# A change to a kernel

A Trainium2 kernel in raw Bass. Each change is traced through the code before it is run; then its result is given, and at the end why.

## The kernel

This version passes the check below. Parts that the changes do not touch are left out, as marked.

~~~python
import concourse.bass as bass
from concourse import mybir
from contextlib import ExitStack
def gated_attention_moe(nc, x, ctx_in, g_xattn, g_ffn, router_w, experts_bias, w1, w3, w2, sw1, sw3, sw2, out):
    fp32 = mybir.dt.float32
    bf16 = mybir.dt.bfloat16
    i32 = mybir.dt.int32
    ALU = mybir.AluOpType
    ACT = mybir.ActivationFunctionType
    X = mybir.AxisListType.X
    P = 128
    B, S, D = x.shape
    NH = 16
    HD = D // NH
    E, _, H = w1.shape
    HC = H // P
    K = 2
    T = 8
    CHUNK = T * P
    CHUNKS = B * S // CHUNK
    TOKEN_WORDS = CHUNK * D
    SCALE = float(HD) ** -0.5
    EPS = 1e-5
    NEG = -1e30
    ROUTED = K * T + E - 1
    HEAD = 3
    TAIL = ROUTED - HEAD
    BLOCKS = ROUTED + T
    FIRST = T + HEAD
    CAND = E * T
    SPARE = E - 1
    REGION = (CAND + SPARE) * P
    XR, YR = 6, 4
    XSLOTS = [len(range(j, ROUTED, XR)) for j in range(XR)]
    SLOTS = [len(range(j, ROUTED, YR)) for j in range(YR)]
    TURN, DOWN = 2, 3
    AHEAD = 2
    FETCH = 5
    LEAD = 12
    GATHERED = 7
    WIDTH = [(NH - g) * HD for g in range(NH)]
    START = [T * sum(WIDTH[:g]) for g in range(NH)]
    PAIRS = T * sum(WIDTH)
    POOL_DIAGS = [g for g in range(NH) if g in (1, 3, 5, 7, 9, 11, 13, 15)]
    DVE_DIAGS = [g for g in range(NH) if g not in POOL_DIAGS]
    PV_COST = 1.2
    QK_AFTER = 2
    def diagonal(g):
        return T * WIDTH[g] / 960 + .06
    FINISH = [("att", "dve", 1, 1.2), ("x1", "dve", 2, 1.3), ("ln2a", "dve", 3, 2.2), ("ln2b0", "act", 6, 0),
              ("ln2b1", "act", 7, 0), ("turn0", "pe", 7, .5), ("turned0", "act", 7, 0), ("turn1", "pe", 8, .5),
              ("turned1", "act", 8, 0), ("logit", "pe", 9, .3), ("top1", "dve", 10, 1.7), ("top2", "dve", 11, 1.7),
              ("rank", "pe", 12, .5), ("pos", "dve", 13, 1.9), ("seq", "pe", 14, .1), ("hit", "dve", 15, .5),
              ("table", "pe", 16, .1), ("tab", "dve", 17, .2)]
    ATTEND = [(("score", g), diagonal(g), 0) for g in DVE_DIAGS + POOL_DIAGS]
    ATTEND += [((name, half), 1.15, 0) for name in ("max", "sub") for half in range(2)]
    ATTEND += [("exp", 0, 0), ("ln1a", 2.2, 0), (("sum", 0), 1.4, 0), (("sum", 1), 1.4, 0)]
    for g in range(NH):
        ATTEND += [(("pv", g), diagonal(g), PV_COST * diagonal(g))]
        if QK_AFTER <= g < QK_AFTER + len(DVE_DIAGS):
            early = DVE_DIAGS[g - QK_AFTER]
            ATTEND += [(("qk", early), diagonal(early), 0)]
    NEXT = ["ln1a"] + [("qk", g) for g in DVE_DIAGS]
    FINISH_DVE = [name for name, engine, _, _ in FINISH if engine == "dve"] + ["share"]
    FINISH_PE = [name for name, engine, _, _ in FINISH if engine == "pe"]
    ATTEND_UNITS = [name for name, _, _ in ATTEND if name != "exp"]
    COMBINE = [(("comb", t), 1.1) for t in range(0, T, 2)]
    def places(blocks, lead, finishes, attends, nexts, combines):
        blocks = [("", 0, 0)] * lead + blocks
        steps = len(blocks) + DOWN if blocks else 1
        at = {}
        spare_dve = [.35 * (lead <= k < len(blocks)) + .27 * (0 <= k - DOWN < len(blocks) and blocks[k - DOWN][0] == "s")
                     for k in range(steps)]
        spare_pe = [.86 * (lead <= k < len(blocks)) + .22 * (lead <= k - TURN < len(blocks)) + .43 * (lead <= k - DOWN < len(blocks)) +
                    .11 * is_routed(blocks, k + AHEAD) for k in range(steps)]
        for name, engine, turn, cost in FINISH if finishes else []:
            turn = min(turn, steps - 1)
            at[name] = turn
            if engine == "dve":
                spare_dve[turn] += cost
            elif engine == "pe":
                spare_pe[turn] += cost
        for n, (name, cost) in enumerate(COMBINE if combines else []):
            at[name] = min(TAIL + GATHERED + 2 * n, steps - 1)
            spare_dve[at[name]] += cost
        if attends:
            for pace in range(100, 10000, 5):
                k, place, dve, pe = 0, {}, 0.0, 0.0
                units = [u for u in ATTEND if nexts or u[0] not in NEXT]
                for name, cd, cp in units:
                    first = place["ln1a"] + 4 if name[0] == "qk" else at["ln2b1"] if name == "ln1a" and finishes else 0
                    while k < min(first, steps - 1) or max(dve + spare_dve[k] + cd / 2, pe + spare_pe[k] + cp / 2) > pace / 100:
                        dve = max(dve + spare_dve[k] - pace / 100, 0.0)
                        pe = max(pe + spare_pe[k] - pace / 100, 0.0)
                        k += 1
                        if k >= steps:
                            break
                    if k >= steps:
                        break
                    place[name] = k
                    dve += cd
                    pe += cp
                if len(place) == len(units):
                    break
            at.update(place)
            if nexts:
                at["ln1b0"] = min(at["ln1a"] + 2, steps - 1)
                at["ln1b1"] = min(at["ln1a"] + 3, steps - 1)
        if finishes:
            at["dexp"] = max(at["exp"], at["top2"]) if attends else at["pos"]
            at["share"] = max(at["dexp"] + 1, at["pos"]) if steps > 1 else 0
        return at
    def blocks_of(m, full=True):
        tail = [("r", 2, r) for r in range(HEAD, ROUTED)] if full else []
        head = ROUTED if m == CHUNKS else HEAD
        return tail + [("s", 1, t) for t in range(T)] + [("r", 1, r) for r in range(head)]
    def is_routed(blocks, k):
        return 0 <= k < len(blocks) and blocks[k][0] == "r"
    def copies(blocks, k):
        return 0 <= k - TURN < len(blocks) or is_routed(blocks, k + AHEAD)
    def copies_of(blocks):
        return sum(copies(blocks, k) for k in range(-AHEAD, len(blocks) + TURN))
    class Step:
        def __init__(self, i, h):
            self.i, self.h = i, h
            self.m = 2 * i + h
            m = self.m
            self.fixed = isinstance(m, int)
            early = self.fixed and m < 2
            self.attends = not self.fixed or m < CHUNKS
            self.blocks = [] if self.fixed and m in (-1, 0, CHUNKS + 1) else blocks_of(m if self.fixed else 2, not early)
            self.steps = len(self.blocks) + DOWN if self.blocks else 1
            self.combines = not early
            self.finishes = not self.fixed or 1 <= m <= CHUNKS
            self.nexts = not self.fixed or m < CHUNKS - 1
            self.lead = LEAD if self.fixed and m == 1 else 0
            self.at = places(self.blocks, self.lead, self.finishes, self.attends, self.nexts,
                             self.combines and not (self.fixed and m > CHUNKS))
            self.norm1 = 0 if self.fixed and m < 0 else 2 * m + 1
            self.buf1 = 0 if self.fixed and m < 0 else 1
            self.norm2 = 2 * m if self.attends else 2 * m - 1
            self.buf2 = 0 if self.attends else 1
            self.n0 = 0 if early else FIRST + (m - 2) * BLOCKS
            self.r0 = 0 if early else HEAD + (m - 2) * ROUTED
            self.s0 = 0 if early else (m - 1) * T
            self.c0 = 0 if early else copies_of(blocks_of(1, False)) + (m - 2) * copies_of(blocks_of(2))
        def units(self, k, names):
            return [u for u in names if self.at.get(u) == k]
        def chunk(self, back):
            return self.m - back
        def parity(self, back):
            return (self.h - back) % 2
        def order(self, back):
            return self.i + (self.h - back - self.parity(back)) // 2
        def copies_through(self, k):
            return self.c0 + sum(copies(self.blocks, j) for j in range(-AHEAD, k + 1))
        def routed_before(self, k):
            return self.r0 + sum(b[0] == "r" for b in self.blocks[:k])
        def shared_before(self, k):
            return self.s0 + sum(b[0] == "s" for b in self.blocks[:k])
    def need(eng, sem, count):
        if not isinstance(count, int) or count > 0:
            eng.wait_ge(sem, count)
    x_f = x.rearrange("b s d -> (b s d)")
    c_f = ctx_in.rearrange("b s d -> (b s d)")
    o_f = out.rearrange("b s d -> (b s d)")
    rows_in = nc.dram_tensor("rows_in", [2 * REGION, D], fp32, kind="Internal").ap()
    rows_out = nc.dram_tensor("rows_out", [2 * REGION, D], fp32, kind="Internal").ap()
    def tokens(flat, at):
        return flat[bass.ds(at, TOKEN_WORDS)].rearrange("(p t d) -> p t d", p=P, t=T)
    stack = ExitStack()
    with stack:
        def sb(name, shape, dt=fp32):
            return stack.enter_context(nc.sbuf_tensor(name, shape, dt))
        def pb(name, shape):
            return stack.enter_context(nc.psum_tensor(name, shape, fp32))
        def sem(name):
            return stack.enter_context(nc.semaphore(name))
        w13 = sb("w13", [P, E + 1, 2 * H])
        w2s = sb("w2s", [P, E + 1, HC * D])
        rw = sb("rw", [E, D])
        rwT = sb("rwT", [P, E])
        bias = sb("bias", [P, E])
        rev = sb("rev", [P, E])
        region = sb("region", [P, 2, E])
        ident = sb("ident", [P, P])
        below = sb("below", [P, P], bf16)
        ones = sb("ones", [P, P], bf16)
        mhalf = sb("mhalf", [P, T])
        eps = sb("eps", [P, T])
        zero = sb("zero", [P, K * T])
        pause = sb("pause", [P, 1])
        pause2 = sb("pause2", [P, 1])
        pause3 = sb("pause3", [P, 1])
        hold = sb("hold", [P, 1])
        num = sb("num", [P, ROUTED])
        owner = sb("owner", [P, E])
        fills = sb("fills", [P, 1])
        cand = sb("cand", [P, 2], bf16)
        candf = sb("candf", [P, 2])
        empty = sb("empty", [P, D])
        gate = sb("gate", [P, 2])
        tg = sb("tg", [P, 2])
        xt = sb("xt", [P, 2, T, D])
        ct = sb("ct", [P, 2, T, D])
        stats = sb("stats", [P, T, 6])
        mv = sb("mv", [P, T, 2])
        ve = sb("ve", [P, T])
        nmean = sb("nmean", [P, T])
        rstd = sb("rstd", [P, 2, T])
        shift = sb("shift", [P, 2, T])
        minus = sb("minus", [P, T])
        xn1 = sb("xn1", [P, T, D])
        prod = sb("prod", [P, PAIRS])
        pv = sb("pv", [P, PAIRS])
        sc = sb("sc", [P, T, NH, NH])
        ex = sb("ex", [P, T, NH, NH])
        mx = sb("mx", [P, T, NH])
        sm = sb("sm", [P, T, NH])
        rs = sb("rs", [P, T, NH])
        att = sb("att", [P, T, D])
        x1 = sb("x1", [P, 2, T, D])
        xn2 = sb("xn2", [P, T, D])
        xnT = sb("xnT", [P, T, P])
        lg = sb("lg", [P, T, E])
        lg2 = sb("lg2", [P, T, E])
# ... lines 227 to 262 left out
        LOGIT = ps_l[:, 0:T * E].rearrange("p (t e) -> p t e", t=T)
        RANK = ps_l[:, T * E:2 * T * E].rearrange("p (t e) -> p t e", t=T)
        COUNT = ps_l[:, 2 * T * E:2 * T * E + E]
        SEQ = ps_l[:, 2 * T * E + E:2 * T * E + E + 1]
        TABLE = ps_l[0:1, 256:256 + 2 * ROUTED]
        names = ("small w cst ident0 ident gates tanh rwt rwtc fill in0 in1 stats mv ve rstd nm shift xn qkp qkd pause pause2 "
                 "score mx sub exp sum rs pv o att x1 xnt xntc logit route d dexp cw mask rank pos posi used "
                 "seqp hit tabp tab sc0 sc1 gu sil eo et y xt turned yev sh part comb out hold pause3").split()
        s = {n: sem("s_" + n) for n in names}
# ... lines 272 to 276 left out
        def diag(buf, g):
            return buf[:, START[g]:START[g] + T * WIDTH[g]]
        def tiled(ap, n):
            return ap.rearrange("p (t w) -> p t w", t=n)
        def paired(ap):
            return ap.rearrange("p (t q d) -> p t q d", t=T, d=HD)
        def by_head(ap):
            return ap.rearrange("p t (q d) -> p t q d", d=HD)
        block = stack.enter_context(nc.Block())
        @block.sync
        def _(sp):
            def load(at, h):
                sp.dma_start(xt[:, h], tokens(x_f, at)).then_inc(s_in[h], 16)
                sp.dma_start(ct[:, h], tokens(c_f, at)).then_inc(s_in[h], 16)
            load(0, 0)
            sp.dma_start(rw[:], router_w).then_inc(s["small"], 16)
# ... lines 293 to 309 left out
            def known(*counts):
                return [c if isinstance(c, int) else sp.to_reg(c) for c in counts]
            def step(st, more):
                blocks = st.blocks
                rows = {}
                def fetch(k):
# ... lines 316 to 319 left out
                    made, scattered, turned = known(chunk + 1 if st.fixed else 1, 16 * K * T * (st.order(back) + 1),
                                                    ROUTED * chunk + (r - XR + 1 if r >= XR else 0) + 1)
                    if r == 0 and st.fixed:
                        sp.wait_ge(s["tab"], made)
                    row = sp.value_load(table[0:1, par, r:r + 1], min_val=0, max_val=CAND + SPARE - 1)
# ... lines 325 to 328 left out
                def store(k):
# ... lines 330 to 336 left out
                    if r == 0:
                        need(sp, s["comb"], combined)
                    if r == ROUTED - 1 and not st.fixed:
                        sp.wait_ge(s["tab"], made_next)
                    sp.dma_start(rows_out[bass.ds(row, P), :], yr[:, j]).then_inc(s_ys[par][j], 16)
                for k in range(FETCH):
                    if k < len(blocks):
                        fetch(k)
                for k in range(st.steps):
                    if k == (0 if st.lead else 3) and more:
                        at = (st.m + 1) * TOKEN_WORDS
                        done, = known(st.m)
                        sp.wait_ge(s["x1"], done)
                        load(at, st.parity(1))
                    if k + FETCH < len(blocks):
                        fetch(k + FETCH)
                    if 0 <= k - DOWN < len(blocks):
                        store(k - DOWN)
            step(Step(0, 1), True)
# ... lines 356 to 362 left out
        def _(pool):
# ... lines 364 to 383 left out
            nc.gpsimd.affine_select(out=ident[:], in_=ident[:], compare_op=ALU.not_equal, fill=1.0, base=0,
                                    pattern=[[-1, P]], channel_multiplier=1).then_inc(s["ident"], 1)
            nc.gpsimd.affine_select(out=below[:], in_=below[:], compare_op=ALU.is_ge, fill=0.0, base=-1,
                                    pattern=[[1, P]], channel_multiplier=-1).then_inc(s["ident"], 1)
            nc.gpsimd.affine_select(out=owner[:], in_=owner[:], compare_op=ALU.is_ge, fill=0.0, base=0,
                                    pattern=[[-T, E]], channel_multiplier=1).then_inc(s["ident"], 1)
            pool.wait_ge(s["ident"], 3)
            nc.gpsimd.affine_select(out=owner[:], in_=owner[:], compare_op=ALU.is_ge, fill=0.0, base=T - 1,
                                    pattern=[[T, E]], channel_multiplier=-1).then_inc(s["ident"], 1)
            pool.wait_ge(s["cst"], 11)
            def inv_std(n, buf):
                pool.wait_ge(s["mv"], T * (n + 1))
                need(pool, s["shift"], n)
                need(pool, s["xn"], T * (n - 1))
                nc.gpsimd.tensor_tensor(ve[:], mv[:, :, 1], eps[:], ALU.add).then_inc(s["ve"], 1)
                nc.gpsimd.tensor_tensor(nmean[:], mv[:, :, 0], minus[:], ALU.mult).then_inc(s["nm"], 1)
                pool.wait_ge(s["ve"], n + 1)
                nc.gpsimd.tensor_tensor(rstd[:, buf], ve[:], mhalf[:], ALU.pow).then_inc(s["rstd"], 1)
                pool.wait_ge(s["nm"], n + 1)
                pool.wait_ge(s["rstd"], n + 1)
                nc.gpsimd.tensor_tensor(shift[:, buf], nmean[:], rstd[:, buf], ALU.mult).then_inc(s["shift"], 1)
            def products(st, diags):
                m = st.m
                if diags[0] == POOL_DIAGS[0]:
                    pool.wait_ge(s["xn"], T * (2 * m if not st.fixed or m > 0 else 1))
                    need(pool, s["score"], NH * m)
                for g in diags:
                    nc.gpsimd.tensor_tensor(tiled(diag(prod, g), T), xn1[:, :, g * HD:],
                                            ct[:, st.h, :, 0:WIDTH[g]], ALU.mult).then_inc(s["qkp"], 1)
            def scatter(st):
                par, c = st.parity(1), st.chunk(1)
                if st.fixed and c == 0:
                    pool.wait_ge(s["fill"], 32)
                pool.wait_ge(s["pos"], c + 1)
                pool.wait_ge(s["comb"], T * (c - 1) + 1) if not isinstance(c, int) or c > 0 else None
                pool.wait_ge(s["xt"], ROUTED * (c - 1) + 1) if not isinstance(c, int) or c > 0 else None
                nc.gpsimd.tensor_tensor(idx[:, par], pos[:], zeroi[:], ALU.add).then_inc(s["posi"], 1)
                pool.wait_ge(s["posi"], c + 1)
                nc.gpsimd.tensor_tensor(pause[:], zero[:, 0:1], zero[:, 1:2], ALU.add).then_inc(s["pause"], 1)
                for k in range(K):
                    for t in range(T):
                        pool.indirect_dma_start(
                            rows_in, bass.IndirectOffsetOnAxis(ap=idx[:, par, k * T + t:k * T + t + 1], axis=0),
                            xn2[:, t], None).then_inc(s_sc[par], 16)
            def gather(st):
                par, c = st.parity(2), st.chunk(2)
                pool.wait_ge(s["out"], 16 * (c + 1))
                for j in range(YR):
                    pool.wait_ge(s_ys[par][j], 16 * SLOTS[j] * (st.order(2) + 1))
                if st.fixed:
                    pool.wait_ge(s["pause2"], c)
                nc.gpsimd.tensor_tensor(pause2[:], zero[:, 0:1], zero[:, 1:2], ALU.add).then_inc(s["pause2"], 1)
                for t in range(T):
                    for k, dst in ((0, ya), (1, yb)):
                        pool.indirect_dma_start(
                            dst[:, t], None, rows_out,
                            bass.IndirectOffsetOnAxis(ap=idx[:, par, k * T + t:k * T + t + 1], axis=0))\
                            .then_inc(s_ga[t], 16)
            def step(st):
                if st.attends:
                    products(st, POOL_DIAGS[:2])
                if st.finishes:
                    inv_std(st.norm2, st.buf2)
                if st.attends:
                    products(st, POOL_DIAGS[2:])
                if st.nexts:
                    inv_std(st.norm1, st.buf1)
                if st.finishes:
                    scatter(st)
                if st.combines:
                    gather(st)
            inv_std(0, 0)
            step(Step(0, 0))
            step(Step(0, 1))
            with pool.Fori(1, CHUNKS // 2 - 1) as i:
                for h in range(2):
                    step(Step(i, h))
            step(Step(CHUNKS // 2 - 1, 0))
            step(Step(CHUNKS // 2 - 1, 1))
            step(Step(CHUNKS // 2, 0))
            step(Step(CHUNKS // 2, 1))
        @block.vector
        def _(dve):
            nc.vector.memset(sc[:], NEG).then_inc(s["route"], 1)
            nc.vector.memset(seq[:], 0.0).then_inc(s["comb"], 1)
            dve.wait_ge(s["cst"], 11)
            dve.wait_ge(s["ident"], 4)
            dve.wait_ge(s["comb"], 1)
            nc.vector.tensor_tensor(cnt[:], owner[:], rev[:], ALU.mult).then_inc(s["route"], 1)
            dve.wait_ge(s["route"], 2)
            nc.vector.reduce_sum(cnt1[:], cnt[:], X).then_inc(s["route"], 1)
            dve.wait_ge(s["route"], 3)
            nc.vector.tensor_scalar(candf[:, 1:2], cnt1[:], -1.0, float(E), ALU.mult, ALU.add).then_inc(s["route"], 1)
            dve.wait_ge(s["route"], 4)
            nc.vector.tensor_copy(cand[:], candf[:]).then_inc(s["route"], 1)
            nc.vector.tensor_scalar(usedf[:], candf[:, 1:2], float(-T * P), None, ALU.mult).then_inc(s["route"], 1)
            dve.wait_ge(s["route"], 6)
            nc.vector.scalar_tensor_tensor(fills[:], candf[:, 0:1], float(P), usedf[:], ALU.mult, ALU.add)\
                .then_inc(s["route"], 1)
            nc.vector.reduce_sum(cnt1[:], owner[:], X).then_inc(s["route"], 1)
            dve.wait_ge(s["route"], 8)
            nc.vector.scalar_tensor_tensor(usedf[:], fills[:], 1.0, cnt1[:], ALU.add, ALU.mult).then_inc(s["route"], 1)
            dve.wait_ge(s["route"], 9)
            nc.vector.tensor_scalar(fills[:], usedf[:], -1.0, None, ALU.add).then_inc(s["route"], 1)
            dve.wait_ge(s["route"], 10)
            R0 = 10
            dve.wait_ge(s["tanh"], 1)
            dve.wait_ge(s["small"], 32)
            def norm_stats(src, n):
                for t in range(T):
                    nc.vector.bn_stats(stats[:, t, :], src[:, t, :]).then_inc(s["stats"], 1)
                dve.wait_ge(s["stats"], T * (n + 1))
                need(dve, s["shift"], n)
                nc.vector.memset(hold[:], 0.0).then_inc(s["hold"], 1)
                for t in range(T):
                    nc.vector.bn_aggr(mv[:, t, :], stats[:, t, :]).then_inc(s["mv"], 1)
            def over_e(ap):
                return ap.unsqueeze(2).broadcast_to([P, T, E])
            LINKS = 20
            def attend(st, unit):
                m, h = st.m, st.h
                ch = ct[:, h]
                nh = st.parity(-1)
                name, g = unit if isinstance(unit, tuple) else (unit, None)
                part = slice(g * T // 2, (g + 1) * T // 2) if name in ("max", "sub", "sum") else None
                if name == "ln1a":
                    dve.wait_ge(s_in[nh], 32 * (st.order(-1) + 1))
                    norm_stats(xt[:, nh], st.norm1)
                elif name == "qk":
                    if g == DVE_DIAGS[0]:
                        dve.wait_ge(s["xn"], T * (st.norm1 + 1))
                    nc.vector.tensor_tensor(tiled(diag(prod, g), T), xn1[:, :, g * HD:], ct[:, nh, :, 0:WIDTH[g]],
                                            ALU.mult).then_inc(s["qkd"], 1)
                elif name == "score":
                    if g in DVE_DIAGS:
                        dve.wait_ge(s["qkd"], len(DVE_DIAGS) * m + DVE_DIAGS.index(g) + 1)
                    else:
                        dve.wait_ge(s["qkp"], len(POOL_DIAGS) * m + POOL_DIAGS.index(g) + 1)
                    nc.vector.tensor_reduce(sc[:, :, g:NH, g], paired(diag(prod, g)), X, ALU.add).then_inc(s["score"], 1)
                elif name == "max":
                    dve.wait_ge(s["score"], NH * (m + 1))
                    nc.vector.reduce_max(mx[:, part], sc[:, part], X).then_inc(s["mx"], 1)
                elif name == "sub":
                    dve.wait_ge(s["mx"], 2 * m + g + 1)
                    nc.vector.tensor_tensor(ex[:, part], sc[:, part], mx[:, part].unsqueeze(3).broadcast_to([P, T // 2, NH, NH]),
                                            ALU.subtract).then_inc(s["sub"], 1)
                elif name == "sum":
                    dve.wait_ge(s["exp"], 2 * m + g + 1)
                    nc.vector.reduce_sum(sm[:, part], ex[:, part], X).then_inc(s["sum"], 1)
                    dve.wait_ge(s["sum"], 2 * m + g + 1)
                    nc.vector.reciprocal(rs[:, part], sm[:, part]).then_inc(s["rs"], 1)
                elif name == "pv":
                    if g == 0:
                        need(dve, s["o"], m)
                        dve.wait_ge(s["exp"], 2 * m + 2)
                    nc.vector.tensor_tensor(paired(diag(pv, g)), by_head(ch)[:, :, 0:NH - g, :],
                                            ex[:, :, g:NH, g].unsqueeze(3).broadcast_to([P, T, NH - g, HD]),
                                            ALU.mult).then_inc(s["pv"], 1)
            def finish(st, unit):
                c, h = st.chunk(1), st.parity(1)
                base = R0 + LINKS * c
                def link(ins, n):
                    ins.then_inc(s["route"], 1)
                    dve.wait_ge(s["route"], base + n)
                def top(k, src):
                    link(nc.vector.reduce_max(m12[:, k], src[:], X), 2 + 6 * k)
                    link(nc.vector.tensor_tensor(eq[:], src[:], over_e(m12[:, k]), ALU.is_equal), 3 + 6 * k)
                    link(nc.vector.tensor_tensor(key[:], eq[:], rev[:].unsqueeze(1).broadcast_to([P, T, E]), ALU.mult), 4 + 6 * k)
                    link(nc.vector.reduce_max(kk[:, k], key[:], X), 5 + 6 * k)
                    link(nc.vector.tensor_tensor(oh[:, k], key[:], over_e(kk[:, k]), ALU.is_equal), 6 + 6 * k)
                if unit == "att":
                    dve.wait_ge(s["rs"], 2 * c + 2)
                    dve.wait_ge(s["o"], c + 1)
                    nc.vector.tensor_tensor(by_head(att[:]), by_head(ps_o[:]),
                                            rs[:].unsqueeze(3).broadcast_to([P, T, NH, HD]), ALU.mult).then_inc(s["att"], 1)
                elif unit == "x1":
                    dve.wait_ge(s["att"], c + 1)
                    nc.vector.scalar_tensor_tensor(x1[:, h], att[:], tg[:, 0:1], xt[:, h], ALU.mult, ALU.add)\
                        .then_inc(s["x1"], 1)
                elif unit == "ln2a":
                    dve.wait_ge(s["x1"], c + 1)
                    nc.vector.memset(hold[:], 0.0).then_inc(s["hold"], 1)
                    norm_stats(x1[:, h], st.norm2)
                elif unit == "top1":
                    dve.wait_ge(s["logit"], c + 1)
                    link(nc.vector.tensor_tensor(lg[:], LOGIT, bias[:].unsqueeze(1).broadcast_to([P, T, E]), ALU.add), 1)
                    top(0, lg)
                elif unit == "top2":
                    link(nc.vector.scalar_tensor_tensor(lg2[:], oh[:, 0], NEG, lg[:], ALU.mult, ALU.add), 7)
                    top(1, lg2)
                    nc.vector.tensor_tensor(mask[:], oh[:, 0], oh[:, 1], ALU.add).then_inc(s["mask"], 1)
                    nc.vector.tensor_tensor(dd[:, 0], m12[:, 1], m12[:, 0], ALU.subtract).then_inc(s["d"], 1)
                elif unit == "pos":
                    dve.wait_ge(s["rank"], c + 1)
                    link(nc.vector.tensor_tensor(posf[:], RANK, region[:, h].unsqueeze(1).broadcast_to([P, T, E]), ALU.add), 13)
                    link(nc.vector.tensor_tensor(posm[:, 0], posf[:], oh[:, 0], ALU.mult), 14)
                    link(nc.vector.tensor_tensor(posm[:, 1], posf[:], oh[:, 1], ALU.mult), 15)
                    need(dve, s["posi"], c)
                    link(nc.vector.reduce_sum(posr[:], posm[:].rearrange("p k t e -> p (k t) e"), X), 16)
                    nc.vector.tensor_copy(pos[:], posr[:]).then_inc(s["pos"], 1)
                    link(nc.vector.tensor_tensor(cnt[:], COUNT, owner[:], ALU.mult), 17)
                    link(nc.vector.reduce_sum(cnt1[:], cnt[:], X), 18)
                    link(nc.vector.tensor_tensor(usedf[:], cnt1[:], fills[:], ALU.is_gt), 19)
                    nc.vector.tensor_copy(used[:], usedf[:]).then_inc(s["used"], 1)
                elif unit == "hit":
                    dve.wait_ge(s["seqp"], c + 1)
                    link(nc.vector.tensor_copy(seq[:], SEQ), 20)
                    nc.vector.tensor_scalar(hit[:], num[:], seq[:], usedf[:], ALU.is_equal, ALU.mult).then_inc(s["hit"], 1)
                elif unit == "tab":
                    dve.wait_ge(s["tabp"], c + 1)
                    nc.vector.tensor_copy(table[0:1, h], TABLE).then_inc(s["tab"], 1)
                elif unit == "share":
                    dve.wait_ge(s["dexp"], c + 1)
                    nc.vector.tensor_scalar(dd[:, 2], dd[:, 1], 1.0, None, ALU.add).then_inc(s["cw"], 1)
                    dve.wait_ge(s["cw"], 4 * c + 1)
                    nc.vector.reciprocal(share[:, 0], dd[:, 2]).then_inc(s["cw"], 1)
                    dve.wait_ge(s["cw"], 4 * c + 2)
                    nc.vector.tensor_tensor(share[:, 1], share[:, 0], dd[:, 1], ALU.mult).then_inc(s["cw"], 1)
                    dve.wait_ge(s["cw"], 4 * c + 3)
                    nc.vector.tensor_scalar(cw[:, h], share[:], tg[:, 1:2], None, ALU.mult).then_inc(s["cw"], 1)
            def expert(st, k):
                blocks = st.blocks
                if 0 <= k < len(blocks):
                    n = st.n0 + k
                    dve.wait_ge(s["sil"], n + 1)
                    need(dve, s["et"], n - 2 if k >= 3 else st.n0)
                    nc.vector.tensor_tensor(eo[:, k % 3], sil[:, k % 2], ps_g[k % 2][:, H:], ALU.mult).then_inc(s["eo"], 1)
                j = k - DOWN
                if 0 <= j < len(blocks) and blocks[j][0] == "s":
                    t = blocks[j][2]
                    par = st.parity(1)
                    dve.wait_ge(s["y"], st.n0 + j + 1)
                    nc.vector.scalar_tensor_tensor(xo[:, par, t], ps_y[j % 2][:, 0:D], tg[:, 1:2], x1[:, par, t],
                                                   ALU.mult, ALU.add).then_inc(s["sh"], 1)
            def combine(st, t0):
                par, c = st.parity(2), st.chunk(2)
                dve.wait_ge(s["cw"], 4 * (c + 1))
                for t in (t0, t0 + 1):
                    dve.wait_ge(s_ga[t], 32 * (c + 1))
                    nc.vector.scalar_tensor_tensor(ya[:, t], ya[:, t], cw[:, par, 0, t:t + 1], xo[:, par, t],
                                                   ALU.mult, ALU.add).then_inc(s["part"], 1)
                for t in (t0, t0 + 1):
                    dve.wait_ge(s["part"], T * c + t + 1)
                    nc.vector.scalar_tensor_tensor(ya[:, t], yb[:, t], cw[:, par, 1, t:t + 1], ya[:, t],
                                                   ALU.mult, ALU.add).then_inc(s["comb"], 1)
            def step(st):
                for k in range(st.lead + st.steps):
                    expert(st, k - st.lead)
                    for unit in st.units(k, FINISH_DVE):
                        finish(st, unit)
                    for unit in st.units(k, ATTEND_UNITS):
                        attend(st, unit)
                    for unit, _ in COMBINE:
                        if st.at.get(unit) == k:
                            combine(st, unit[1])
                if st.combines and not st.attends and st.m == CHUNKS + 1:
                    for t in range(0, T, 2):
                        combine(st, t)
            for unit in NEXT:
                attend(Step(-1, 1), unit)
            step(Step(0, 0))
            step(Step(0, 1))
            with dve.Fori(1, CHUNKS // 2 - 1) as i:
                for h in range(2):
                    step(Step(i, h))
            step(Step(CHUNKS // 2 - 1, 0))
            step(Step(CHUNKS // 2 - 1, 1))
            step(Step(CHUNKS // 2, 0))
            step(Step(CHUNKS // 2, 1))
        @block.scalar
        def _(act):
# ... lines 655 to 661 left out
            def normalise(src, dst, n, buf, half):
                act.wait_ge(s["shift"], n + 1)
                for t in range(half * T // 2, (half + 1) * T // 2):
                    nc.scalar.activation(dst[:, t], src[:, t], ACT.Identity, bias=shift[:, buf, t:t + 1],
                                         scale=rstd[:, buf, t:t + 1]).then_inc(s["xn"], 1)
            def attend(st, unit):
                m = st.m
                if unit in ("ln1b0", "ln1b1"):
                    need(act, s["qkp"], len(POOL_DIAGS) * (m + 1))
                    need(act, s["qkd"], len(DVE_DIAGS) * (m + 1))
                    normalise(xt[:, st.parity(-1)], xn1, st.norm1, st.buf1, unit == "ln1b1")
                elif unit == "exp":
                    for half in range(2):
                        act.wait_ge(s["sub"], 2 * m + half + 1)
                        part = slice(half * T // 2, (half + 1) * T // 2)
                        nc.scalar.activation(ex[:, part], ex[:, part], ACT.Exp, scale=SCALE).then_inc(s["exp"], 1)
            def finish(st, unit):
                c, back = st.chunk(1), 1
                if unit in ("ln2b0", "ln2b1"):
                    if not st.fixed or c > 0:
                        act.wait_ge(s_sc[st.parity(back + 1)], 16 * K * T * (st.order(back + 1) + 1))
                        act.wait_ge(s["xnt"], T * c)
                    normalise(x1[:, st.parity(back)], xn2, st.norm2, st.buf2, unit == "ln2b1")
                elif unit in ("turned0", "turned1"):
                    half = int(unit == "turned1")
                    need(act, s["gu"], st.n0)
                    act.wait_ge(s["xnt"], T * c + T // 2 * (half + 1))
                    nc.scalar.copy(xnT[:, half * T // 2:(half + 1) * T // 2], ps_x[:]).then_inc(s["xntc"], 1)
                elif unit == "dexp":
                    act.wait_ge(s["d"], c + 1)
                    nc.scalar.activation(dd[:, 1], dd[:, 0], ACT.Exp).then_inc(s["dexp"], 1)
            def result(st):
                c = st.chunk(2)
                at = c * TOKEN_WORDS
                at = at if st.fixed else act.snap(at)
                act.wait_ge(s["comb"], T * (c + 1) + 1)
                act.dma_start(tokens(o_f, at), ya[:]).then_inc(s["out"], 16)
            def expert(st, k):
                blocks = st.blocks
                if 0 <= k < len(blocks):
                    n = st.n0 + k
                    act.wait_ge(s["gu"], n + 1)
                    need(act, s["eo"], n - 1 if k >= 2 else st.n0)
                    nc.scalar.activation(sil[:, k % 2], ps_g[k % 2][:, 0:H], ACT.Silu).then_inc(s["sil"], 1)
                if copies(blocks, k):
                    first, last = HC * P, HC * P
                    if 0 <= k - TURN < len(blocks):
                        act.wait_ge(s["et"], st.n0 + k - TURN + 1)
                        first = 0
                    if is_routed(blocks, k + AHEAD):
                        act.wait_ge(s["xt"], st.routed_before(k + AHEAD) + 2)
                        last += P
                    need(act, s["gu"], st.n0 + min(max(k, 0), len(blocks)))
                    need(act, s["y"], st.n0 + max(k - DOWN - 1, 0))
                    nc.scalar.copy(turned[:, k % 3, first:last], ps_e[:, first:last]).then_inc(s["turned"], 1)
                j = k - DOWN
                if 0 <= j < len(blocks) and blocks[j][0] == "r":
                    _, back, r = blocks[j]
                    par = st.parity(back)
# ... lines 721 to 726 left out
            def step(st):
                for k in range(-AHEAD if st.blocks else 0, st.lead + st.steps):
                    expert(st, k - st.lead)
                    for unit in st.units(k, ["ln2b0", "ln2b1", "turned0", "turned1"]):
                        finish(st, unit)
                    for unit in st.units(k, ["exp"]):
                        attend(st, unit)
                    for unit in st.units(k, ["dexp"]):
# ... lines 735 to 752 left out
        def _(pe):
# ... lines 754 to 759 left out
            def attend(st, g):
                m = st.m
                if g == 0:
                    need(pe, s["att"], m)
                pe.wait_ge(s["pv"], NH * m + g + 1)
                half = T // 2
                for n in range(2):
                    last = nc.tensor.matmul(ps_o[:, n * half:(n + 1) * half, g * HD:], ident[:],
                                            tiled(diag(pv, g), T)[:, n * half:(n + 1) * half, :],
                                            start=(g == 0), stop=(g == NH - 1))
                if g == NH - 1:
                    last.then_inc(s["o"], 1)
            def finish(st, unit):
                c = st.chunk(1)
                if unit in ("turn0", "turn1"):
# ... lines 775 to 778 left out
                    for t in range(half * T // 2, (half + 1) * T // 2):
                        nc.tensor.transpose(ps_x[:, t % (T // 2)], xn2[:, t, :], ident[:]).then_inc(s["xnt"], 1)
                elif unit == "logit":
                    pe.wait_ge(s["xntc"], 2 * c + 2)
                    for t in range(T):
                        last = nc.tensor.matmul(LOGIT[:, t], xnT[:, t], rwT[:], start=True, stop=True)
                    last.then_inc(s["logit"], 1)
                elif unit == "rank":
                    pe.wait_ge(s["mask"], c + 1)
                    nc.tensor.matmul(RANK, below[:], mask[:], start=True, stop=False)
# ... lines 789 to 792 left out
                    last.then_inc(s["rank"], 1)
                elif unit == "seq":
                    pe.wait_ge(s["used"], c + 1)
                    nc.tensor.matmul(SEQ, below[:], used[:], start=True, stop=True).then_inc(s["seqp"], 1)
                elif unit == "table":
                    pe.wait_ge(s["hit"], c + 1)
                    for n in range(2):
# ... lines 800 to 802 left out
            def step(st):
                blocks = st.blocks
                which = {}
                def turn_rows(k):
                    _, back, r = blocks[k]
                    q = st.routed_before(k)
                    j = r % XR
                    pe.wait_ge(s_xl[j], 16 * (XSLOTS[j] * st.chunk(back) + r // XR + 1))
                    nc.tensor.transpose(ps_e[:, HC * P:], xr[:, j], ident[:]).then_inc(s["xt"], 1)
                def look_up(k):
                    _, back, r = blocks[k]
                    which[k] = pe.value_load(table[0:1, st.parity(back), ROUTED + r:ROUTED + r + 1], min_val=0, max_val=E)
                def weights(buf, k):
                    return buf[:, E] if blocks[k][0] == "s" else buf[:, bass.ds(which[k], 1)]
                def up(k):
                    n = st.n0 + k
                    if blocks[k][0] == "s":
                        rows = xnT[:, blocks[k][2]]
                        pe.wait_ge(s["xntc"], 2 * st.m)
                    else:
                        rows = turned[:, (k - AHEAD) % 3, HC * P:]
                        pe.wait_ge(s["turned"], st.copies_through(k - AHEAD))
                    need(pe, s["eo"], n - 1 if k >= 2 else st.n0)
                    if k + 1 < len(blocks) and blocks[k + 1][0] == "r" and blocks[k + 1][2] == 0:
                        pe.wait_ge(s["tab"], st.chunk(blocks[k + 1][1]) + 1)
                    nc.tensor.matmul(ps_g[k % 2][:], rows, weights(w13, k), start=True, stop=True).then_inc(s["gu"], 1)
                def turn(k):
                    n = st.n0 + k
                    pe.wait_ge(s["eo"], n + 1)
                    for c in range(HC):
                        last = nc.tensor.transpose(ps_e[:, c * P:(c + 1) * P], eo[:, k % 3, c * P:(c + 1) * P], ident[:])
                    last.then_inc(s["et"], 1)
# ... lines 835 to 851 left out
                for turn_no in range(-AHEAD if blocks else 0, st.lead + st.steps):
                    k = turn_no - st.lead
                    if 0 <= k < len(blocks):
                        up(k)
                    if k >= -1 and is_routed(blocks, k + 1):
                        look_up(k + 1)
                    if 0 <= k - DOWN < len(blocks):
                        down(k - DOWN)
                        which.pop(k - DOWN, None)
                    if copies(blocks, k):
                        need(pe, s["turned"], st.copies_through(k - 1))
                    if 0 <= k - TURN < len(blocks):
                        turn(k - TURN)
                    if is_routed(blocks, k + AHEAD):
                        turn_rows(k + AHEAD)
                    for unit in ATTEND_UNITS:
                        if unit[0] == "pv" and unit in st.at and min(st.at[unit] + 1, st.lead + st.steps - 1) == turn_no:
                            attend(st, unit[1])
                    for unit in st.units(turn_no, FINISH_PE):
# ... lines 871 to 880 left out
_INS = ["x", "ctx_1024", "g_xattn", "g_ffn", "L0_ffn_router_w", "L0_ffn_experts_bias", "L0_ffn_w1", "L0_ffn_w3",
        "L0_ffn_w2", "L0_ffn_sw1", "L0_ffn_sw3", "L0_ffn_sw2"]
def kernel(**inputs):
# ... lines 884 to 889 left out
    for name in _INS:
        a = _np.ascontiguousarray(inputs[name])
        arrays[f"in_{name}"] = a
        args.append(nc.dram_tensor(f"in_{name}", a.shape, _mybir.dt.from_np(a.dtype), kind="ExternalInput").ap())
    shape = inputs["x"].shape
    args.append(nc.dram_tensor("out_0", shape, _mybir.dt.float32, kind="ExternalOutput").ap())
# ... lines 896 to 899 left out
~~~

## The check

Each version is built for the chip and then run in the instruction-level simulator with its race detector on. The run must end, and the outputs must be finite and agree with the reference within bounds. A version can fail by a data race, a semaphore race, a deadlock, NaN or inf, wrong values, a read of memory that it has not written, or a refusal by the build. The simulator fills memory that was never written with NaN and refuses most reads of bytes that still belong to an earlier tile. The race detector takes semaphore waits and drains, with what follows from them, as order. Queue order serves between TensorE's matmuls and transposes, except in the row-tile case below; on another engine it does not order a compute instruction's write after an earlier compute instruction's read, whatever the distance. It also counts as data races, when nothing orders them, two engines on one PSUM bank and 32-partition quadrant, reads included; two matmuls from different row tiles of one tiling mode into one bank and quadrant; and two Pool instructions in which different Q7 cores both read or both write the same 16 partitions, the cores being counted from each operand's start partition. A wait on an engine's compute instruction covers its earlier compute instructions. Most reads of SBUF or PSUM bytes last written under another tensor's name are refused, padding included.

## Change 1, to the kernel above

~~~diff
--- before.py
+++ after.py
@@ -52,15 +52,15 @@
               ("turned1", "act", 8, 0), ("logit", "pe", 9, .3), ("top1", "dve", 10, 1.7), ("top2", "dve", 11, 1.7),
               ("rank", "pe", 12, .5), ("pos", "dve", 13, 1.9), ("seq", "pe", 14, .1), ("hit", "dve", 15, .5),
               ("table", "pe", 16, .1), ("tab", "dve", 17, .2)]
-    ATTEND = [(("score", g), diagonal(g), 0) for g in DVE_DIAGS + POOL_DIAGS]
+    ATTEND = [(("score", g), diagonal(g), 0) for g in POOL_DIAGS]
     ATTEND += [((name, half), 1.15, 0) for name in ("max", "sub") for half in range(2)]
     ATTEND += [("exp", 0, 0), ("ln1a", 2.2, 0), (("sum", 0), 1.4, 0), (("sum", 1), 1.4, 0)]
     for g in range(NH):
         ATTEND += [(("pv", g), diagonal(g), PV_COST * diagonal(g))]
         if QK_AFTER <= g < QK_AFTER + len(DVE_DIAGS):
             early = DVE_DIAGS[g - QK_AFTER]
-            ATTEND += [(("qk", early), diagonal(early), 0)]
-    NEXT = ["ln1a"] + [("qk", g) for g in DVE_DIAGS]
+            ATTEND += [(("qk", early), diagonal(early), 0), (("score", early), diagonal(early), 0)]
+    NEXT = ["ln1a"] + [(name, g) for g in DVE_DIAGS for name in ("qk", "score")]
     FINISH_DVE = [name for name, engine, _, _ in FINISH if engine == "dve"] + ["share"]
     FINISH_PE = [name for name, engine, _, _ in FINISH if engine == "pe"]
     ATTEND_UNITS = [name for name, _, _ in ATTEND if name != "exp"]
@@ -516,7 +516,7 @@
                                             ALU.mult).then_inc(s["qkd"], 1)
                 elif name == "score":
                     if g in DVE_DIAGS:
-                        dve.wait_ge(s["qkd"], len(DVE_DIAGS) * m + DVE_DIAGS.index(g) + 1)
+                        dve.wait_ge(s["qkd"], len(DVE_DIAGS) * (m + 1) + DVE_DIAGS.index(g) + 1)
                     else:
                         dve.wait_ge(s["qkp"], len(POOL_DIAGS) * m + POOL_DIAGS.index(g) + 1)
                     nc.vector.tensor_reduce(sc[:, :, g:NH, g], paired(diag(prod, g)), X, ALU.add).then_inc(s["score"], 1)
~~~

### Trace

1. The diff, in order.
   - `ATTEND` head: only `POOL_DIAGS` scores (1,3,...,15) come first. This touches placements.
   - `ATTEND` loop: `("score", early)` follows each `("qk", early)`. It touches `prod`, `sc`, and sems `qkd` and `score`.
   - `NEXT`: alternates qk and score. It drives the prelude and the `nexts` filter.
   - The score wait for `DVE_DIAGS` uses `m + 1`.

2. Counts of `score`. The prelude runs with m = -1 and gives 8 even scores, whose waits are `qkd` 1..8. Step 0 adds 8 pool scores, so `max` at `NH * 1` = 16 is met, and then 8 more make 24. Step 1 adds 8, making 32 for its `max`. In the last attending step `nexts` is False, so the even scores drop out; the step before made them. Pool's `need(pool, s["score"], NH * m)` is reached exactly when the pool scores of step m-1 are done, which are the reads of the diagonals it overwrites. The counts agree.

3. Does an early score overwrite `sc` while `sub` of chunk m still reads it? The write comes after `pv` 0, which has `dve.wait_ge(s["exp"], 2 * m + 2)`. The exp halves waited for `sub` 2m+1 and 2m+2, and each `sub` waited for its `mx`. That chain orders the write. The memset of `sc` is covered by the `route` waits before the prelude.

4. Does the next `qk` overwrite `prod` under a score's read? `max` of the next step waits for `NH * (m + 1)`, which includes the early scores, and precedes `qk` in list order. Closed. Operand shapes and engines are those of the old score instruction.

5. Removing the even scores from the front moves the pool scores to earlier turns. What does Pool need before it can supply them? Its `step` issues `products(st, POOL_DIAGS[:2])` (diagonals 1, 3), then `inv_std(st.norm2, ...)`, then `products(st, POOL_DIAGS[2:])`. `inv_std` begins `pool.wait_ge(s["mv"], T * (n + 1))`. Those `mv` increments come from `ln2a` on the Vector queue, placed by `FINISH` at turn 3. So the score of diagonal 5 must not be issued before turn 3.

6. Placement for m = 1, by hand. The transposes and `xnT` of P rows fed to `w13` point to D = 128, HD = 8. `lead` = 12 and blocks are 8 + 3, so steps = 12 + 11 + 3 = 26. `spare_dve` at turns 0..3 is 0, 1.2, 1.3, 2.2.
   - Attend cost: pool scores 4.75, even qk and score 10.56, pv 10.03, max/sub 4.6, ln1a 2.2, sums 2.8, together about 34.9.
   - Spare: finish 10.7, experts 3.85 + 2.16, together about 16.7.
   - The total of 51.6 over 26 turns puts the accepted pace near 2.0 or above, never near 1.6.

7. At pace 2.0:
   - Turn 0: score 1 (cost 1.06) tests .53, placed. Score 3 (.927) tests 1.06 + .46 = 1.52, placed; dve = 1.99. Score 5 (.793) tests 1.99 + .40 = 2.39, so the turn advances, and dve becomes 0.
   - Turn 1: 0 + 1.2 + .40 = 1.60, placed. The PE term is 0, since padded blocks are not routed and a score has cp 0.

   A pace of 2.39 or more puts score 5 in turn 0. Any pace between still gives turn 1. Both are before turn 3.

8. Follow it on the queues in `Step(0, 1)`, m = 1. Vector at turn 1 runs `att` and then its attend units. The score of 5 does `dve.wait_ge(s["qkp"], 8 * 1 + 2 + 1)` = 11. Pool has given 8 + 2 = 10, and stands in `inv_std(2, 0)` waiting for `mv` >= 24. The prelude gave 8 and `ln1a` of step 0 gave 8 more; the last 8 belong to `ln2a` of this step at turn 3, behind the waiting Vector instruction. Each waits for the other.

9. Did the old list avoid this? Eight even scores cost 5.28 before the first pool score, with 2.5 of finish work in turns 1 and 2, so at pace 2 diagonal 5 could not come before turn 3. Step 0 has `finishes` False, so it has no `inv_std` of norm2 between products and passes through.

10. Partly omitted bodies (`fetch`, `store`, `down`, the PE remainder) supply neither `qkp` nor `mv` in the printed code; the deciding lines are all printed. The data orders and counts of steps 2 to 4 hold, so no race is met first. The forecast is a cycle between Vector and Pool in chunk step 1, fixed by program order on both queues and independent of timing.

Verdict before the run: it deadlocks (chance of passing: 4 in 100).

### Result

The version deadlocked.

~~~text
DeadlockException: Deadlock detected!
simulate(): machine quiescent with 37 timeline(s) still parked — deadlock:
  core 0 I-3198: parked on SemWait { wait: SyncWait { sync_type: semaphore, id: 113, ant_name: Some("s_mv"), wait_mode: sem_ge_imm, wait_value: Some(24), wait_reg: None }, receive_overhead_ns: 8 }
  core 0 I-4237: parked on SemWait { wait: SyncWait { sync_type: semaphore, id: 119, ant_name: Some("s_qkp"), wait_mode: sem_ge_imm, wait_value: Some(11), wait_reg: None }, receive_overhead_ns: 7 }
  core 0 I-6452: parked on SemWait { wait: SyncWait { sync_type: semaphore, id: 117, ant_name: Some("s_shift"), wait_mode: sem_ge_imm, wait_value: Some(3), wait_reg: None }, receive_overhead_ns: 8 }
[cut]
~~~

## Trying a fix

Step 8 found this. The wait for `s_mv` >= 24 is Pool's in `inv_std(2, 0)`, and the wait for `s_qkp` >= 11 is Vector's before the score of diagonal 5. The wait for `s_shift` >= 3 is ScalarE's in `normalise`, a follower. With Pool's order kept, the repair must place that score at or after `ln2a`.

~~~diff
--- before.py
+++ after.py
@@ -90,4 +90,6 @@
                 for name, cd, cp in units:
                     first = place["ln1a"] + 4 if name[0] == "qk" else at["ln2b1"] if name == "ln1a" and finishes else 0
+                    if finishes and name == ("score", POOL_DIAGS[2]):
+                        first = at["ln2a"]
                     while k < min(first, steps - 1) or max(dve + spare_dve[k] + cd / 2, pe + spare_pe[k] + cp / 2) > pace / 100:
                         dve = max(dve + spare_dve[k] - pace / 100, 0.0)
~~~

`places` never moves `k` back, so bounding the score of diagonal 5 holds every later unit too, and within a turn Vector runs `finish` before `attend`. Diagonals 1 and 3 may stay early, because Pool issues them before `inv_std`. No semaphore count changes. The remaining risk is a changed placement that exposes another queue cycle, such as `ln1a` against the gathers; it still lands well before the combines, so this weighs little. Chance of passing: 88 in 100.

The patched version passed the check.

The pass confirms that holding diagonal 5 to the turn of `ln2a` or later breaks the cycle, and that no other queue cycle showed; the patched version was not run on a chip. The patch cures the fault. It keeps the early even scores and both early pool scores, and gives up only turns 0 to 2 for diagonal 5 and the units after it, where `finishes` holds. No other printed place needs the bound.

## Why change 1 failed

The deciding rule is in the code: each queue stands at an unmet wait whose increments lie behind the other's. Before the change, only the 5.28 units of even scores at the front of `ATTEND` pushed diagonal 5 past `ln2a`; no bound in `places` did. The Trainium skill's page on debugging hangs names unsatisfiable semaphore waits as a cause, so a chip would hang too (not run).

The trace in hindsight. The forecast was right. Step 8 decided it, and it holds. Step 7 recounts: 1.06 + .927 = 1.987, so score 5 tests 2.383 at turn 0 and 1.597 at turn 1. Step 6 recounts to 34.9 + 16.7 = 51.6 over 26 turns, about 1.99. Step 9 also holds: 5.28 + 1.987 = 7.27 of scores plus finish work exceeds three turns at pace 2.

Step 6 inferred D = 128 from shapes, because the inputs are not printed. The result agrees with the turn derived from it. The failing run stopped at the deadlock, so it tests the data orders of steps 3 and 4 only up to there; the patched version keeps those early scores and passed.

To carry over. When a cost-based placer's unit list is reordered, list every wait another engine meets before it issues the products the units consume. Then check, for each kind of step, that the placement still puts the consumer after the unit that releases that wait; an explicit bound keeps this true when costs move.
